# Edge-load and index start-up reordering, partial-tile gathers and scatters, deeper gather lead, and tail waits in the GNN message-passing kernel

A Trainium2 kernel in raw Bass, reviewed for correctness before it was run.

## The reference

~~~python
import numpy as np
import jax
import jax.numpy as jnp
def _softmax(x, axis=-1):
    return jax.nn.softmax(x, axis=axis)
def _gelu(x):
    return jax.nn.gelu(x, approximate=True)
def _silu(x):
    return jax.nn.silu(x)
def _sigmoid(x):
    return jax.nn.sigmoid(x)
def _layernorm(x, axis=-1, eps=1e-05):
    m = jnp.mean(x, axis=axis, keepdims=True)
    v = jnp.var(x, axis=axis, keepdims=True)
    return (x - m) / jnp.sqrt(v + eps)
def _scatter_add(tgt, idx, src, axis=0):
    return tgt.at[idx].add(src)
def _segment_sum(src, seg, n):
    return jax.ops.segment_sum(src, seg, n)
kernel_name = 'mk_gnn_resnorm_d1_gnn_r32_950bf6'
def setup_inputs(seed: int=0):
    np.random.seed(seed)
    _w = jnp.asarray
    def _rec_inputs():
        import jax
        import jax.numpy as jnp
        _gk = jax.random.key(seed)
        x = -0.000202 + 1 * jax.random.normal(jax.random.fold_in(_gk, 1), (50000, 128), jnp.float32)
        src = jax.random.randint(jax.random.fold_in(_gk, 2), (50000,), 0, 50000, jnp.int32)
        dst = jnp.minimum((50000 * jax.random.uniform(jax.random.fold_in(_gk, 3), (50000,)) ** 2.0).astype(jnp.int32), 49999)
        _o = jnp.argsort(dst, stable=True)
        src = src[_o]
        dst = dst[_o]
        edge_attr_3 = -0.000451519 + 1.00018 * jax.random.normal(jax.random.fold_in(_gk, 12), (50000, 3), jnp.float32)
        edge_weight = jax.random.uniform(jax.random.fold_in(_gk, 13), (50000,), jnp.float32, 0.0, 0.999998)
        return (x, src, dst, edge_attr_3, edge_weight)
    x, src, dst, edge_attr_3, edge_weight = _rec_inputs()
    def _L0_gnn_setup():
        import jax, jax.numpy as jnp
        import numpy as np
        N = 50000
        E = 25000
        MUL = 32
        NB = 8
        R_MAX = 1.0
        AVG = 16.0
        SQ3 = 3.0 ** 0.5
        def _radial_embedding(r):
            x = jnp.clip(r / R_MAX, 0.0, 1.0)
            centers = jnp.arange(NB, dtype=jnp.float32) / (NB - 1)
            sigma = 1.0 / (NB - 1)
            emb = jnp.exp(-0.5 * ((x[:, None] - centers[None, :]) / sigma) ** 2)
            emb = emb * NB ** 0.5 * (r <= R_MAX).astype(jnp.float32)[:, None]
            return emb
        key = jax.random.key(seed)
        k = jax.random.split(key, 12)
        inp = {'node_feats': jax.random.normal(k[0], (N, 4 * MUL), dtype=jnp.float32), 'edge_vec': jax.random.normal(k[1], (E, 3), dtype=jnp.float32), 'edge_length': jax.random.uniform(k[2], (E,), dtype=jnp.float32), 'senders': jax.random.randint(k[3], (E,), 0, N, dtype=jnp.int32), 'receivers': jax.random.randint(k[4], (E,), 0, N, dtype=jnp.int32), 'num_nodes': N, 'W_up0': jax.random.normal(k[5], (MUL, MUL), dtype=jnp.float32), 'W_up1': jax.random.normal(k[6], (MUL, MUL), dtype=jnp.float32), 'mlp_w0': jax.random.normal(k[7], (NB, 64), dtype=jnp.float32) / NB ** 0.5, 'mlp_b0': jnp.zeros((64,), dtype=jnp.float32), 'mlp_w1': jax.random.normal(k[8], (64, 64), dtype=jnp.float32) / 8.0, 'mlp_b1': jnp.zeros((64,), dtype=jnp.float32), 'mlp_w2': jax.random.normal(k[9], (64, 4 * MUL), dtype=jnp.float32) / 8.0, 'mlp_b2': jnp.zeros((4 * MUL,), dtype=jnp.float32), 'W_out0': jax.random.normal(k[10], (2 * MUL, MUL), dtype=jnp.float32), 'W_out1': jax.random.normal(k[11], (2 * MUL, MUL), dtype=jnp.float32)}
        return inp
    _L0_gnn_all = _L0_gnn_setup()
    _L0_gnn_in = {k: v for k, v in _L0_gnn_all.items() if k in ('W_up0', 'W_up1', 'mlp_w0', 'mlp_b0', 'mlp_w1', 'mlp_b1', 'mlp_w2', 'mlp_b2', 'W_out0', 'W_out1')}
    del _L0_gnn_all
    return {'x': x, 'src': src, 'dst': dst, 'edge_attr_3': edge_attr_3, 'edge_weight': edge_weight, 'L0_gnn_W_up0': _L0_gnn_in['W_up0'], 'L0_gnn_W_up1': _L0_gnn_in['W_up1'], 'L0_gnn_mlp_w0': _L0_gnn_in['mlp_w0'], 'L0_gnn_mlp_b0': _L0_gnn_in['mlp_b0'], 'L0_gnn_mlp_w1': _L0_gnn_in['mlp_w1'], 'L0_gnn_mlp_b1': _L0_gnn_in['mlp_b1'], 'L0_gnn_mlp_w2': _L0_gnn_in['mlp_w2'], 'L0_gnn_mlp_b2': _L0_gnn_in['mlp_b2'], 'L0_gnn_W_out0': _L0_gnn_in['W_out0'], 'L0_gnn_W_out1': _L0_gnn_in['W_out1']}
def reference(x, src, dst, edge_attr_3, edge_weight, L0_gnn_W_up0, L0_gnn_W_up1, L0_gnn_mlp_w0, L0_gnn_mlp_b0, L0_gnn_mlp_w1, L0_gnn_mlp_b1, L0_gnn_mlp_w2, L0_gnn_mlp_b2, L0_gnn_W_out0, L0_gnn_W_out1):
    import jax
    import jax.numpy as jnp
    def _L0_gnn_ref(node_feats, edge_vec, edge_length, senders, receivers, num_nodes, W_up0, W_up1, mlp_w0, mlp_b0, mlp_w1, mlp_b1, mlp_w2, mlp_b2, W_out0, W_out1):
        import jax, jax.numpy as jnp
        import numpy as np
        N = 50000
        E = 25000
        MUL = 32
        NB = 8
        R_MAX = 1.0
        AVG = 16.0
        SQ3 = 3.0 ** 0.5
        def _radial_embedding(r):
            x = jnp.clip(r / R_MAX, 0.0, 1.0)
            centers = jnp.arange(NB, dtype=jnp.float32) / (NB - 1)
            sigma = 1.0 / (NB - 1)
            emb = jnp.exp(-0.5 * ((x[:, None] - centers[None, :]) / sigma) ** 2)
            emb = emb * NB ** 0.5 * (r <= R_MAX).astype(jnp.float32)[:, None]
            return emb
        f32 = jnp.float32
        rhat = edge_vec / (jnp.linalg.norm(edge_vec, axis=-1, keepdims=True) + 1e-12)
        Y1 = SQ3 * rhat
        emb = _radial_embedding(edge_length)
        h = jax.nn.silu(emb @ mlp_w0 + mlp_b0)
        h = jax.nn.silu(h @ mlp_w1 + mlp_b1)
        w = (h @ mlp_w2 + mlp_b2).reshape(-1, 4, MUL)
        s = node_feats[:, :MUL]
        v = node_feats[:, MUL:].reshape(-1, MUL, 3)
        xs = s @ W_up0 / f32(MUL) ** 0.5
        xv = jnp.einsum('nmc,mk->nkc', v, W_up1) / f32(MUL) ** 0.5
        ss = xs[senders]
        vv = xv[senders]
        m0 = w[:, 0] * ss
        m1 = w[:, 1][:, :, None] * ss[:, :, None] * Y1[:, None, :]
        m2 = w[:, 2][:, :, None] * vv
        m3 = w[:, 3] * (jnp.einsum('emc,ec->em', vv, Y1) / SQ3)
        mid_s = jnp.concatenate([m0, m3], axis=1)
        mid_v = jnp.concatenate([m1, m2], axis=1)
        msg_s = jax.ops.segment_sum(mid_s, receivers, num_segments=num_nodes)
        msg_v = jax.ops.segment_sum(mid_v, receivers, num_segments=num_nodes)
        out_s = msg_s @ W_out0 / f32(2 * MUL) ** 0.5
        out_v = jnp.einsum('nmc,mk->nkc', msg_v, W_out1) / f32(2 * MUL) ** 0.5
        out = jnp.concatenate([out_s, out_v.reshape(-1, 3 * MUL)], axis=1)
        return out / max(AVG, 1e-08)
    x = _layernorm(x + _L0_gnn_ref(x, edge_attr_3, edge_weight, src, dst, 50000, L0_gnn_W_up0, L0_gnn_W_up1, L0_gnn_mlp_w0, L0_gnn_mlp_b0, L0_gnn_mlp_w1, L0_gnn_mlp_b1, L0_gnn_mlp_w2, L0_gnn_mlp_b2, L0_gnn_W_out0, L0_gnn_W_out1), axis=-1)
    return x
_drawn_inputs = setup_inputs
def setup_inputs(seed=0):
    import zlib
    import numpy as np
    out = dict(_drawn_inputs(seed))
    spreads = {'L0_gnn_mlp_b0': (0.0, 0.8), 'L0_gnn_mlp_b1': (0.0, 0.8), 'L0_gnn_mlp_b2': (0.0, 0.8)}
    factors = {'edge_attr_3': 3.121,
     'edge_weight': 3.14,
     'L0_gnn_W_up0': 3.032,
     'L0_gnn_W_up1': 2.972,
     'L0_gnn_W_out0': 4.398}
    for name, (base, spread) in spreads.items():
        noise = np.random.default_rng([zlib.crc32(name.encode()), seed]).standard_normal(out[name].shape)
        drawn = base * np.exp(spread * noise) if base else spread * noise
        out[name] = jnp.asarray(drawn.astype(out[name].dtype))
    for name, factor in factors.items():
        out[name] = (out[name] * factor).astype(out[name].dtype)
    return out
~~~

## The kernel before

This version passed the check below.

Parts that the change does not touch are left out, as marked.

~~~python
from contextlib import ExitStack
import concourse.bass as bass
from concourse import mybir
from concourse.alu_op_type import AluOpType as ALU
F32 = mybir.dt.float32
I32 = mybir.dt.int32
ACT = mybir.ActivationFunctionType
AX_X = mybir.AxisListType.X
P = 128
N = 50000
E = 50000
D = 128
MUL = 32
NB = 8
HID = 64
AVG = 16.0
EPS = 1e-5
G = 4
ROWE = G * P
UNITS = -(-E // ROWE)
FULL = E // ROWE
TILES = UNITS * G
PAIRS = UNITS // 2
LAG = 6
RING = 4
SRING = 8
STATS_AFTER = 4
NORM_AFTER = STATS_AFTER + 1
RATE = 3 / 4
FAR = 100.0
DENSE_FROM = 4
SPARE = (G + 1) * P
MIDW = 9 * MUL
ROWS = 13
CHUNK = P * ROWS
STEP = CHUNK - 6
CHUNKS = 30
REST_ROWS = 2
REST = P * REST_ROWS
PIECE = 625
PIECES = N // PIECE
PIECES_FIRST = 2
ROUNDS = 3
SSTEPS = 5 + 3 * ROUNDS
RSQRT_BITS = float(0x5f3759df)
assert UNITS % 2 == 0 and LAG <= SRING and (UNITS - 2) % SRING == 0 and UNITS <= P and FULL == UNITS - 1 and FULL >= 96
assert NORM_AFTER > STATS_AFTER and NORM_AFTER > RING // 2 and (UNITS - 2) % RING == 0 and CHUNKS % 2 == 0 and PIECES % 2 == 0 and N % PIECE == 0 and N - CHUNK - (CHUNKS - 1) * STEP in range(REST + 1)
def bass_gnn(nc, x, src, dst, edge_vec, edge_len, W_up0, W_up1, w0, b0, w1, b1, w2, b2, W_out0, W_out1, out):
    acc = nc.dram_tensor("acc", (N + SPARE, D), F32, kind="Internal").ap()
    ctx = ExitStack()
    with ctx:
        def sb(name, shape, dt=F32):
            return ctx.enter_context(nc.sbuf_tensor(name, shape, dt))
        def psum(name, shape):
            return ctx.enter_context(nc.psum_tensor(name, shape, F32))
        def sem(name):
            return ctx.enter_context(nc.semaphore(name))
        ident = sb("ident", [P, P])
        backward = sb("backward", [P, P])
        earlier = sb("earlier", [P, P])
        dump_row = sb("dump_row", [P, G], I32)
# ... lines 62 to 75 left out
        outw = sb("outw", [P, 2, 2 * MUL])
        src_raw = sb("src_raw", [UNITS, G, P], I32)
        dst_raw = sb("dst_raw", [UNITS, G, P], I32)
        src_rawf = sb("src_rawf", [UNITS, G, P])
        dst_rawf = sb("dst_rawf", [UNITS, G, P])
        len_raw = sb("len_raw", [UNITS, G, P])
        vec_raw = sb("vec_raw", [UNITS, G, P, 3])
        low_raw = sb("low_raw", [UNITS, G])
        high_raw = sb("high_raw", [UNITS, G])
# ... lines 85 to 94 left out
        final_int = sb("final_int", [1, PAIRS], I32)
        rising = sb("rising", [1, PAIRS])
        final = sb("final", [1, 1 + PAIRS])
        fresh = sb("fresh", [1, PAIRS])
        half_chunk = sb("half_chunk", [1, PAIRS])
        dense_orders = sb("dense_orders", [1, NORM_AFTER + PAIRS], I32)
        done_count = sb("done_count", [1, 3], I32)
        done_odd = sb("done_odd", [1, 3])
        done_half = sb("done_half", [1, 3], I32)
        dst_all = sb("dst_all", [P, UNITS, G])
        gap_all = sb("gap_all", [P, UNITS, G])
        index = sb("index", [P, UNITS, 2, G], I32)
        vec_all = sb("vec_all", [P, TILES, 3])
        vec_sq = sb("vec_sq", [P, TILES, 3])
# ... lines 109 to 112 left out
        basis_all = sb("basis_all", [P, TILES, NB])
        sender = sb("sender", [P, SRING, G, D])
        basis = sb("basis", [P, 2, G * NB])
        dst_now = sb("dst_now", [P, 2, G])
# ... lines 117 to 128 left out
        sumT = sb("sumT", [P, 2, G, 2, P])
        msg = sb("msg", [P, RING, G, D])
        total = sb("total", [P, 4, ROWS, D])
        normed = sb("normed", [P, 2, ROWS, D])
# ... lines 133 to 140 left out
        ps_hid = psum("ps_hid", [P, 4, P])
        ps_sT = psum("ps_sT", [P, G * P])
        ps_up = psum("ps_up", [P, G, D])
        ps_wts = psum("ps_wts", [P, G, D])
        ps_dst = psum("ps_dst", [P, G, P])
        ps_sum = [psum(f"ps_sum{r}", [P, 2, 2, P]) for r in range(2)]
        ps_msg = psum("ps_msg", [P, G, D])
        ps_src, ps_len, ps_low, ps_high = ps_sT[:, :].rearrange("p (i e) -> p i e", i=G), ps_wts, ps_msg, ps_hid
        ps_vec = [ps_up] + [a[:, :, :, :].rearrange("p i h e -> p (i h) e") for a in ps_sum]
        cleared = sem("cleared")
        consts = sem("consts")
        loaded = sem("loaded")
        edges_in = sem("edges_in")
        edges_f32 = sem("edges_f32")
        tile_ends = sem("tile_ends")
        planes = sem("planes")
        ends_ps = sem("ends_ps")
        act_planes = sem("act_planes")
        acc_init = [sem(f"acc_init{b}") for b in range(2)]
        spare_rows = sem("spare_rows")
        table_step = sem("table_step")
        scatter_tables = sem("scatter_tables")
        tables = sem("tables")
        dve_pre = sem("dve_pre")
        act_pre = sem("act_pre")
# ... lines 166 to 169 left out
        zeroed = sem("zeroed")
        index_in = sem("index_in")
        pool_passed = sem("pool_passed")
        sp_passed = sem("sp_passed")
# ... lines 174 to 196 left out
        sum_ready = [sem(f"sum_ready{r}") for r in range(2)]
        msg_ps = sem("msg_ps")
        msg_ready = sem("msg_ready")
        slot_done = [[sem(f"slot_done{b}_{i}") for i in range(G)] for b in range(2)]
        total_in = [sem(f"total_in{b}") for b in range(2)]
        stat_step = sem("stat_step")
        shift_ready = sem("shift_ready")
        stats_ready = sem("stats_ready")
        normed_ready = sem("normed_ready")
        stored = [sem(f"stored{b}") for b in range(2)]
        block = ctx.enter_context(nc.Block())
        WEIGHT_DMAS = 1 + 3 + G + 2 + 2 + 4 + 1 + 4
        def load_edges(engine, arrays):
            for to, v, w in arrays:
                flat = v if w == 1 else v.rearrange("e c -> (e c)")
                rows = to[:, :, :].rearrange("r q p -> r (q p)") if w == 1 else to[:, :, :, :].rearrange("r q p c -> r (q p c)")
                engine.dma_start(rows[0:96, :], flat[0:96 * ROWE * w].rearrange("(r e) -> r e", r=96)
                                 ).then_inc(edges_in, 16)
            engine.wait_ge(cleared, 4)
            for to, v, w in arrays:
                flat = v if w == 1 else v.rearrange("e c -> (e c)")
                rows = to[:, :, :].rearrange("r q p -> r (q p)") if w == 1 else to[:, :, :, :].rearrange("r q p c -> r (q p c)")
                for r0, r1 in ((96, FULL), (FULL, UNITS)):
                    n = (min(E, r1 * ROWE) - r0 * ROWE) * w
                    engine.dma_start(rows[r0:r1, 0:n // (r1 - r0)],
                                     flat[r0 * ROWE * w:r0 * ROWE * w + n].rearrange("(r e) -> r e", r=r1 - r0)
                                     ).then_inc(edges_in, 16)
        def column(v):
            return v.rearrange("(k a) -> k a", a=1)
        def wide(a, axis, n):
            a = a.unsqueeze(axis)
            shape = list(a.shape)
            shape[axis] = n
            return a.broadcast_to(shape)
        def turns(a, w):
            return a.rearrange("p (j w) (r q) -> p w q j r", w=2, r=2)[:, w]
        def row_tiles(a, w):
            return a[:, w:w + 3:2, 0:UNITS].rearrange("p q (j r) -> p q j r", r=2)
        @block.sync
        def _(sp):
            load_edges(sp, [(dst_raw, dst, 1), (vec_raw, edge_vec, 3)])
            sp.wait_ge(zeroed, 1)
            sp.dma_start(acc[N:N + SPARE, :].rearrange("(p k) d -> p k d", p=P), zeros[:, :, :]).then_inc(spare_rows, 16)
            def copy(h, b, waits=True):
                if waits:
                    sp.wait_ge(acc_init[b], 16 * h)
                    sp.sem_inc(sp_passed, 1)
                rows = bass.ds(N - PIECE - (2 * h + b) * PIECE, PIECE)
                to, of = (a[rows, :].rearrange("n d -> (n d)").rearrange("(p f) -> p f", p=P) for a in (acc, x))
                sp.dma_start(to, of).then_inc(acc_init[b], 16)
            for k in range(PIECES_FIRST):
                copy(k // 2, k % 2, waits=k >= 2)
            sp.wait_ge(consts, 1)
            sp.dma_start(up_raw[0:MUL, 0:MUL], W_up0).then_inc(loaded, 16)
            for c in range(3):
                rows = up_raw[MUL + c:MUL + c + 3 * (MUL - 1) + 1:3, MUL * (c + 1):MUL * (c + 2)]
                sp.dma_start(rows, W_up1).then_inc(loaded, 16)
            for i in range(G):
                sp.dma_start(mlp0_raw[NB * i:NB * (i + 1), i // 2, HID * (i % 2):HID * (i % 2 + 1)], w0
                             ).then_inc(loaded, 16)
            for s in range(2):
                half = slice(HID * s, HID * (s + 1))
                sp.dma_start(mlp1[half, half], w1).then_inc(loaded, 16)
                sp.dma_start(mlp2[half, s, :], w2).then_inc(loaded, 16)
# ... lines 261 to 263 left out
            for h in range(2):
                for k in range(2):
                    w = W_out0 if h == 0 and k == 0 else W_out1
                    sp.dma_start(out_raw[2 * MUL * k:2 * MUL * (k + 1), h, MUL * k:MUL * (k + 1)], w
                                 ).then_inc(loaded, 16)
# ... lines 269 to 274 left out
            def load(h, b):
                c = 2 * h + b
                sp.wait_ge(stats_ready, c + 1)
                sp.wait_ge(normed_ready, c + 1)
                sp.dma_start(total[:, bass.ds(2 * (h % 2) + b, 1), :, :].rearrange("p b r d -> p (b r d)"),
                             acc[bass.ds(N - CHUNK - c * STEP, CHUNK), :].rearrange("(p r) d -> p (r d)", p=P)
                             ).then_inc(total_in[b], 16)
            def landed(j):
                for i in range(G):
                    sp.wait_ge(slot_done[1][i], 16 * j + 32)
            def store(h, b):
# ... lines 286 to 288 left out
                sp.sem_inc(sp_passed, 1)
                sp.dma_start(out[bass.ds(N - CHUNK - c * STEP, CHUNK), :].rearrange("(p r) d -> p (r d)", p=P),
                             normed[:, b, :, :].rearrange("p r d -> p (r d)")).then_inc(stored[b], 16)
            def orders_of(at):
                order = sp.value_load(dense_orders[0:1, bass.ds(at, 1)], min_val=0, max_val=2 * CHUNKS - 2)
                return [(order // 4, b, (order // 2 if b else order) % 2) for b in range(2)]
            def pair(j, stores=True):
                if stores:
                    for h, b, now in orders_of(j + 1):
                        with sp.If(now):
                            store(h, b)
                for h, b, now in orders_of(j + NORM_AFTER):
                    with sp.If(now):
                        landed(j)
                        load(h, b)
            with sp.Fori(0, PAIRS - 1) as j:
                pair(j)
            pair(PAIRS - 1, stores=False)
            landed(PAIRS - 1)
            done = sp.value_load(done_count[0:1, 0:1], min_val=0, max_val=CHUNKS)
            half = sp.value_load(done_half[0:1, 0:1], min_val=0, max_val=CHUNKS // 2 - 1)
            with sp.If(done % 2):
                load(half, 1)
            with sp.If(CHUNKS // 2 - (done + 1) // 2):
                with sp.Fori((done + 1) // 2, CHUNKS // 2) as h:
                    for b in range(2):
                        load(h, b)
            sp.wait_ge(stats_ready, CHUNKS + 1)
            sp.wait_ge(normed_ready, CHUNKS + 1)
            sp.dma_start(total[:, CHUNKS % 4, 0:REST_ROWS, :].rearrange("p r d -> p (r d)"),
                         acc[0:REST, :].rearrange("(p r) d -> p (r d)", p=P)).then_inc(total_in[0], 16)
            for b in range(2):
                sp.wait_ge(stored[b], 16 * (CHUNKS // 2 + 2 - b))
        @block.gpsimd
        def _(pool):
            pool.memset(src_raw[96:UNITS, :, :], 0).then_inc(cleared, 1)
            pool.iota(dst_raw[96:UNITS, :, :], [[0, G], [1, P]], base=N + G * P, channel_multiplier=0).then_inc(cleared, 1)
            pool.memset(len_raw[96:UNITS, :, :], 0.0).then_inc(cleared, 1)
            pool.memset(vec_raw[96:UNITS, :, :, :], 0.0).then_inc(cleared, 1)
            pool.wait_ge(cleared, 4)
            pool.iota(dump_row[:, :], [[P, G]], base=N, channel_multiplier=1).then_inc(cleared, 1)
            for a in (up_raw[:, :], mlp0_raw[:, :, :], mlp1[:, :], mlp2[:, :, :]):
                pool.memset(a, 0.0)
            pool.memset(out_raw[:, :, :], 0.0).then_inc(consts, 1)
            for k in range(NB):
                pool.memset(minus_k[:, k:k + 1], float(-k))
            pool.memset(ident[:, :], 0.0)
            pool.memset(backward[:, :], 0.0)
            pool.iota(by_index[:, :], [[1, PAIRS]], base=0, channel_multiplier=0,
                      allow_small_or_imprecise_dtypes=True)
            pool.memset(final[:, :], 0.0)
            pool.memset(dense_orders[:, :], 0)
            pool.memset(meet[:, :, :], 0.0)
            for a in least:
                pool.memset(a[:, :], float(N))
            pool.memset(earlier[:, :], 1.0).then_inc(consts, 1)
            pool.wait_ge(consts, 2)
            pool.affine_select(out=ident[:, :], in_=ident[:, :], compare_op=ALU.not_equal, fill=1.0,
                               base=0, pattern=[[-1, P]], channel_multiplier=1).then_inc(consts, 1)
            pool.affine_select(out=backward[:, :], in_=backward[:, :], compare_op=ALU.not_equal, fill=1.0,
                               base=1 - UNITS, pattern=[[1, P]], channel_multiplier=1).then_inc(consts, 1)
            pool.affine_select(out=earlier[:, :], in_=earlier[:, :], compare_op=ALU.is_gt, fill=0.0,
                               base=0, pattern=[[-1, P]], channel_multiplier=1).then_inc(consts, 1)
            def landed(n):
                return slot_done[n // G % 2][n % G], 16 * (n // G // 2) + 32
            def here(u, i):
                return (slot_done[u][i], 16) if u < 2 else (gathered[u % 2][i], 16 * (u // 2))
            def gathers(u):
                if u >= SRING:
                    pool.wait_ge(senderT_ps, u - SRING + 1)
                for i in range(G):
                    if u >= 1:
                        pool.wait_ge(*here(u - 1, i))
                    pool.indirect_dma_start(sender[:, u % SRING, i, :], None, x,
                                            bass.IndirectOffsetOnAxis(ap=index[:, u, 0, i:i + 1], axis=0)
                                            ).then_inc(here(u, i)[0], 16)
            def scatters(v):
                order = pool.value_load(scatter_orders[0:1, v:v + 1], min_val=2, max_val=2 * PIECES - 1)
                pool.wait_ge(acc_init[0], 16 * (order // 4) + 16)
                pool.wait_ge(acc_init[1], 16 * ((order + 2) // 4))
                meets = order % 2
                pool.wait_ge(rows_ready, v + 1)
                pool.wait_ge(msg_ready, v + 1)
                for i in range(G):
                    n = G * v + i
                    if n >= 3:
                        pool.wait_ge(*landed(n - 3))
                    for of in (n - 2, n - 1) if i == 0 else (n - 1,):
                        if of >= 0:
                            to, count_after = landed(of)
                            pool.wait_ge(to, count_after - 16 + 16 * meets)
                    pool.sem_inc(pool_passed, 1)
                    pool.indirect_dma_start(acc, bass.IndirectOffsetOnAxis(ap=index[:, v, 1, i:i + 1], axis=0),
                                            msg[:, v % RING, i, :], None, compute_op=ALU.add
                                            ).then_inc(slot_done[v % 2][i], 16)
            pool.wait_ge(index_in, 1)
            for u in range(LAG):
                gathers(u)
            pool.wait_ge(spare_rows, 16)
            pool.wait_ge(scatter_tables, 1)
            for v in range(UNITS):
                if v + LAG < UNITS:
                    gathers(v + LAG)
                scatters(v)
        @block.tensor
        def _(pe):
            pe.wait_ge(consts, 5)
            pe.wait_ge(edges_f32, 1)
            pe.wait_ge(edges_in, 16 * 12)
            for a, to in ((src_rawf, ps_src), (dst_rawf, ps_dst), (len_raw, ps_len)):
                for q in range(G):
                    mm = pe.transpose(to[:, q, 0:UNITS], a[:, q, :], backward[0:UNITS, 0:UNITS])
                mm.then_inc(planes, 1)
            for c, to in enumerate(ps_vec):
                for q in range(G):
                    mm = pe.transpose(to[:, q, 0:UNITS], vec_raw[:, q, :, c], backward[0:UNITS, 0:UNITS])
                mm.then_inc(planes, 1)
            pe.wait_ge(tile_ends, 2)
            for a, to in ((low_raw, ps_low), (high_raw, ps_high)):
                for q in range(G):
                    mm = pe.transpose(to[0:1, q, 0:UNITS], a[:, q:q + 1], backward[0:UNITS, 0:UNITS])
                mm.then_inc(ends_ps, 1)
            pe.wait_ge(weights, 6)
            pe.wait_ge(act_planes, 4)
            pe.wait_ge(prepared, 3)
            pe.wait_ge(index_in, 1)
            pe.wait_ge(loaded, 16 * WEIGHT_DMAS)
            def turn(u, k):
# ... lines 417 to 428 left out
                for i in range(G):
                    if k < 2:
                        pe.wait_ge(slot_done[b][i], 16)
                    else:
                        pe.wait_ge(gathered[b][i], 8 * (u - b))
                    mm = pe.transpose(ps_sT[:, P * i:P * (i + 1)], sender[:, k % SRING, i, :], ident[:, :])
                mm.then_inc(senderT_ps, 1)
            def hidden0(u, k):
# ... lines 437 to 497 left out
                    project_out(u - 1, k - 1)
            turn(0, 0)
            for u in range(SRING):
                unit(u, u)
            with pe.Fori(1, (UNITS - 2) // SRING) as j:
                for k in range(SRING):
                    unit(SRING * j + k, SRING + k)
            unit(UNITS - 2, UNITS - 2)
            unit(UNITS - 1, UNITS - 1, following=False)
            unit(UNITS, UNITS, tail=True)
        @block.scalar
        def _(act):
            load_edges(act, [(src_raw, src, 1), (len_raw, edge_len, 1)])
            for b in range(2):
                act.dma_start(start[:, b:b + 1], column(b0)).then_inc(stored[b], 16)
            len_units = len_all[:, :].rearrange("p (v i) -> p v i", i=G)
            vec_units = vec_all[:, :, :].rearrange("p (v i) c -> p v i c", i=G)
            for k, (a, to) in enumerate([(ps_len, len_units)] + [(ps_vec[c], vec_units[:, :, :, c]) for c in range(3)]):
                act.wait_ge(planes, 3 + k)
                for w in range(2):
                    mm = act.copy(turns(to, w), row_tiles(a, w))
                mm.then_inc(act_planes, 1)
            act.wait_ge(dve_pre, 3)
            for k in range(NB):
                mm = act.activation(basis_all[:, :, k], len_clip[:, :], ACT.Square, scale=float(NB - 1),
# ... lines 523 to 532 left out
            for k in range(4):
                for h in range(2):
                    rows = slice(MUL * k, MUL * (k + 1))
                    y = 3 ** 0.5 if k == 2 or (k == 0 and h == 1) else 1.0
                    mm = act.mul(outw[rows, h, :], out_raw[rows, h, :], by * y)
                mm.then_inc(weights, 1)
            def stage(u, k):
                b = k % 2
                act.copy(basis[:, b, :].rearrange("p (i k) -> p i k", k=NB), basis_all[:, bass.ds(u * G, G), :])
                act.copy(dst_now[:, b, :], dst_all[:, bass.ds(u, 1), :].rearrange("p v i -> p (v i)")
                         ).then_inc(basis_staged, 1)
            def sums_out(v, k, r):
# ... lines 545 to 547 left out
            def msg_out(v, k):
                b = k % 2
                act.wait_ge(msg_ps, v + 1)
                slot = bass.ds(v % RING, 1)
                if k >= RING:
                    for i in range(G):
                        act.wait_ge(slot_done[b][i], 8 * (v - b) - 8 * RING + 32)
                act.copy(msg[:, slot, :, 0:MUL].rearrange("p s i k -> p (s i) k"), ps_msg[:, :, 0:MUL])
                act.copy(msg[:, slot, :, MUL:D].rearrange("p s i (k c) -> p (s i) c k", c=3),
                         ps_msg[:, :, MUL:D].rearrange("p i (c k) -> p i c k", c=3)).then_inc(msg_ready, 1)
            def turned(u, k, stage_next=True):
# ... lines 559 to 565 left out
            def silu0(u, k):
                act.wait_ge(hid0_ps, u + 1)
                act.activation(hid0[:, k % 2, :], ps_hid[:, 0:2, :].rearrange("p q e -> p (q e)"), ACT.Silu,
                               bias=bias0[:, :]).then_inc(hid0_ready, 1)
            def unit(u, k, tail=False, meanwhile=None):
                b = k % 2
                if not tail:
# ... lines 573 to 590 left out
            act.sem_inc(normed_ready, 4)
            def normalise(h, b, part, rows=ROWS, store=False):
                c = 2 * h + b
                if part == 0:
                    act.wait_ge(shift_ready, c + 1)
                    act.wait_ge(stored[b], 16 * h + 16)
                quarter = bass.ds(2 * (h % 2) + b, 1)
                half = (rows + 1) // 2
                for r in (range(half, rows) if part else range(half)):
                    mm = act.activation(normed[:, b, r, :],
                                        total[:, quarter, r, :].rearrange("p b d -> p (b d)"), ACT.Identity,
                                        scale=rstd[:, b, r:r + 1], bias=shift[:, b, r:r + 1])
                if part == 0:
                    return
                mm.then_inc(normed_ready, 1)
                if not store:
                    return
                act.wait_ge(normed_ready, c + 5)
                act.wait_ge(stored[1 - b], 16 * h + 16 + 16 * b)
                to = out[bass.ds(N - CHUNK - c * STEP, CHUNK) if rows == ROWS else slice(0, REST), :]
                act.dma_start(to.rearrange("(p r) d -> p (r d)", p=P),
                              normed[:, b, 0:rows, :].rearrange("p r d -> p (r d)")).then_inc(stored[b], 16)
            def pair(j, k):
                order = act.value_load(dense_orders[0:1, bass.ds(j, 1)], min_val=0, max_val=2 * CHUNKS - 2)
                for part in range(2):
                    def dense():
                        for b in range(2):
                            with act.If((order // 2 if b else order) % 2):
                                normalise(order // 4, b, part)
                    unit(2 * j + part, k + part, meanwhile=dense)
            stage(0, 0)
            stage(1, 1)
            turned(0, 0)
            first = RING // 2 + 1
            for u in range(2 * first):
                unit(u, u)
            act.wait_ge(tables, 1)
            with act.Fori(first, PAIRS - 2) as j:
                pair(j, 2 * first)
            for j in range(PAIRS - 2, PAIRS):
                pair(j, 2 * j)
            unit(UNITS, UNITS, tail=True)
            done = act.value_load(done_count[0:1, 2:3], min_val=0, max_val=CHUNKS)
            half = act.value_load(done_half[0:1, 2:3], min_val=0, max_val=CHUNKS // 2 - 1)
            with act.If(done % 2):
                for part in range(2):
                    normalise(half, 1, part, store=True)
            with act.If(CHUNKS // 2 - (done + 1) // 2):
                with act.Fori((done + 1) // 2, CHUNKS // 2) as h:
                    for b in range(2):
                        for part in range(2):
                            normalise(h, b, part, store=True)
            for part in range(2):
                normalise(CHUNKS // 2, 0, part, REST_ROWS, store=True)
        @block.vector
        def _(dve):
            dve.memset(zeros[:, :, :], 0.0).then_inc(zeroed, 1)
            dve.wait_ge(edges_in, 16 * 12)
            dve.tensor_copy(src_rawf[:, :, :], src_raw[:, :, :])
            dve.tensor_copy(dst_rawf[:, :, :], dst_raw[:, :, :]).then_inc(edges_f32, 1)
            dve.wait_ge(edges_f32, 1)
            dve.tensor_reduce(low_raw[:, :], dst_rawf[:, :, :], AX_X, ALU.min).then_inc(tile_ends, 1)
            dve.tensor_reduce(high_raw[:, :], dst_rawf[:, :, :], AX_X, ALU.max).then_inc(tile_ends, 1)
            dve.wait_ge(planes, 1)
            for w in range(2):
                mm = dve.tensor_copy(turns(index[:, 0:UNITS, 0, :], w), row_tiles(ps_src, w))
            mm.then_inc(index_in, 1)
            dve.wait_ge(planes, 2)
            for w in range(2):
                dve.tensor_copy(turns(dst_all[:, :, :], w), row_tiles(ps_dst, w)).then_inc(prepared, 1)
            dve.wait_ge(ends_ps, 2)
            for w in range(2):
                dve.tensor_scalar(turns(low[:, :, :], w), row_tiles(ps_high[0:1, :, :], w), -1.0, float(N - 1),
                                  ALU.mult, ALU.add)
                mm = dve.tensor_scalar(turns(high[:, :, :], w), row_tiles(ps_low[0:1, :, :], w), -1.0, float(N - 1),
                                       ALU.mult, ALU.add)
            mm.then_inc(prepared, 1)
            dve.wait_ge(act_planes, 4)
            dve.tensor_copy(dump_rowf[:, :], dump_row[:, :]).then_inc(dump_ready, 1)
            dve.wait_ge(prepared, 2)
            dve.wait_ge(dump_ready, 1)
            dve.tensor_tensor(gap_all[:, :, :], wide(dump_rowf[:, :], 1, UNITS), dst_all[:, :, :], ALU.subtract
                              ).then_inc(prepared, 1)
            dve.wait_ge(act_planes, 4)
            dve.tensor_scalar(len_clip[:, :], len_all[:, :], 0.0, 1.0, ALU.max, ALU.min).then_inc(dve_pre, 1)
            dve.tensor_scalar(beyond[:, :], len_all[:, :], 1.0, FAR, ALU.is_gt, ALU.mult).then_inc(dve_pre, 1)
            dve.wait_ge(dve_pre, 2)
            dve.tensor_tensor(len_clip[:, :], len_clip[:, :], beyond[:, :], ALU.add).then_inc(dve_pre, 1)
            dve.tensor_tensor(vec_sq[:, :, :], vec_all[:, :, :], vec_all[:, :, :], ALU.mult).then_inc(dve_pre, 1)
            dve.wait_ge(dve_pre, 4)
            dve.tensor_reduce(norm[:, :], vec_sq[:, :, :], AX_X, ALU.add).then_inc(dve_pre, 1)
            def directions():
                dve.wait_ge(act_pre, 3)
                dve.tensor_scalar(norm[:, :], norm[:, :], 1e-12, None, ALU.add).then_inc(dve_pre, 1)
                dve.wait_ge(dve_pre, 6)
                dve.reciprocal(norm[:, :], norm[:, :]).then_inc(dve_pre, 1)
# ... lines 687 to 695 left out
            def make_scatter_orders():
# ... lines 697 to 705 left out
                link(mm)
                link(dve.tensor_tensor(meet[:, 0, :], meet[:, 0, :], meet[:, 1, :], ALU.max))
                link(dve.tensor_reduce(meet_unit[:, :], meet[:, 0, :].rearrange("p (v i) -> p v i", i=G), AX_X, ALU.max))
                link(dve.tensor_reduce(pieces[:, :], high[:, :, :], AX_X, ALU.max))
                link(dve.tensor_scalar(piece_int[:, :], pieces[:, :], -(PIECE - 1) / 2, 1.0 / PIECE, ALU.add, ALU.mult))
                link(dve.tensor_copy(pieces[:, :], piece_int[:, :]))
                link(dve.tensor_scalar(pieces[:, :], pieces[:, :], 1.0, float(PIECES - 1), ALU.max, ALU.min))
                dve.scalar_tensor_tensor(out=scatter_orders[:, :], in0=pieces[:, :], scalar=2.0, in1=meet_unit[:, :],
                                         op0=ALU.mult, op1=ALU.add).then_inc(scatter_tables, 1)
            def make_dense_orders():
                link(dve.tensor_reduce(least[0][:, 0:UNITS], low[:, :, :], AX_X, ALU.min))
                link(dve.tensor_copy(least[1][:, 0:UNITS], least[0][:, 1:UNITS + 1]))
                now, reach = 1, 1
                link(dve.tensor_scalar(least[0][:, 0:UNITS], least[1][:, 0:UNITS], float(N), None, ALU.min))
                now = 0
                while reach < UNITS:
                    link(dve.tensor_tensor(least[1 - now][:, 0:UNITS], least[now][:, 0:UNITS],
                                           least[now][:, reach:UNITS + reach], ALU.min))
                    now, reach = 1 - now, 2 * reach
                by_pair = least[now][:, 0:UNITS].rearrange("p (j b) -> p j b", b=2)[:, :, 1]
                link(dve.tensor_scalar(final_int[:, :], by_pair, -(STEP - 1) / 2 - (CHUNK - STEP), 1.0 / STEP, ALU.add, ALU.mult))
                link(dve.tensor_copy(rising[:, :], final_int[:, :]))
                link(dve.tensor_scalar(rising[:, :], rising[:, :], float(CHUNKS), 0.0, ALU.min, ALU.max))
# ... lines 729 to 753 left out
                dve.scalar_tensor_tensor(out=dense_orders[:, NORM_AFTER:NORM_AFTER + PAIRS], in0=half_chunk[:, :],
                                         scalar=4.0, in1=fresh[:, :], op0=ALU.mult, op1=ALU.add).then_inc(tables, 1)
                dve.wait_ge(tables, 1)
            make_scatter_orders()
# ... lines 758 to 771 left out
            def receiver_rows(u, k, step):
                b = k % 2
                if step == 0:
                    dve.wait_ge(counted, u + 1)
                    dve.scalar_tensor_tensor(out=rowf[:, b, :], in0=count[:, b, :], scalar=1.0,
                                             in1=gap_all[:, bass.ds(u, 1), :].rearrange("p v i -> p (v i)"),
                                             op0=ALU.min, op1=ALU.mult).then_inc(rowf_ready, 1)
                else:
                    dve.wait_ge(rowf_ready, u + 1)
                    dve.tensor_tensor(index[:, bass.ds(u, 1), 1, :].rearrange("p s i -> p (s i)"),
                                      rowf[:, b, :], dst_all[:, bass.ds(u, 1), :].rearrange("p v i -> p (v i)"),
                                      ALU.add).then_inc(rows_ready, 1)
            def products(u, k):
                b = k % 2
# ... lines 786 to 797 left out
                dve.wait_ge(wts_ps, u + 1)
                dve.tensor_tensor(w, ps_wts[:, :, :], wide(bias2[:, :], 1, G), ALU.add).then_inc(wts_ready, 1)
                dve.wait_ge(wts_ready, u + 1)
                dve.tensor_tensor(md[:, :, 8 * MUL:9 * MUL], w[:, :, MUL:2 * MUL], s, ALU.mult
# ... lines 802 to 811 left out
            def unit(u, k, following=True):
                products(u, k)
                if following:
                    equal_receivers(u + 1, k + 1)
            def moments(h, b, rows=ROWS):
                c = 2 * h + b
                quarter = bass.ds(2 * (h % 2) + b, 1)
# ... lines 819 to 821 left out
                mm.then_inc(stats_ready, 1)
            def statistics(h, b, rows=ROWS):
                c = 2 * h + b
                st = stats[:, 0:rows, :]
# ... lines 826 to 833 left out
                dve.scalar_tensor_tensor(out=gs, in0=hg, scalar=0.25, in1=hg, op0=ALU.mult, op1=ALU.mult)
                dve.tensor_scalar(vr, vr, 1.0 / D, EPS, ALU.mult, ALU.add).then_inc(stat_step, 1)
                dve.wait_ge(stat_step, step + 2)
                dve.tensor_tensor(vr, vr, gs, ALU.add).then_inc(stat_step, 1)
                dve.wait_ge(stat_step, step + 3)
                dve.tensor_scalar(bt, vr.bitcast(I32), 1, None, ALU.logical_shift_right).then_inc(stat_step, 1)
                dve.wait_ge(stat_step, step + 4)
                dve.wait_ge(normed_ready, c + 3)
                dve.tensor_scalar(rs.bitcast(I32), bt, -1.0, RSQRT_BITS, ALU.mult, ALU.add).then_inc(stat_step, 1)
                for k in range(ROUNDS):
                    dve.wait_ge(stat_step, step + 5 + 3 * k)
# ... lines 845 to 882 left out
_INS = ['x', 'src', 'dst', 'edge_attr_3', 'edge_weight', 'L0_gnn_W_up0', 'L0_gnn_W_up1', 'L0_gnn_mlp_w0',
        'L0_gnn_mlp_b0', 'L0_gnn_mlp_w1', 'L0_gnn_mlp_b1', 'L0_gnn_mlp_w2', 'L0_gnn_mlp_b2', 'L0_gnn_W_out0',
        'L0_gnn_W_out1']
def kernel(**inputs):
# ... lines 887 to 892 left out
    for name in _INS:
        a = _np.ascontiguousarray(inputs[name])
        arrays[f"in_{name}_dram"] = a
        args.append(nc.dram_tensor(f"in_{name}_dram", a.shape, _mybir.dt.from_np(a.dtype), kind="ExternalInput").ap())
    args.append(nc.dram_tensor("out_0_dram", (N, D), F32, kind="ExternalOutput").ap())
# ... lines 898 to 901 left out
~~~

## The change

The change shortens the start-up path to the first gather. The `src` edges get their own load, clear, cast and transpose chain, so `index` is ready before the other edge arrays arrive. Gathers run seven units ahead instead of six, and the two tiles past the end of the edge list move only the rows they need, over a zeroed `sender`. At the tail, the sync engine waits for the last scatters only just before a load that reads `acc`.

~~~diff
--- before.py
+++ after.py
@@ -20,9 +20,9 @@
 UNITS = -(-E // ROWE)
 FULL = E // ROWE
 TILES = UNITS * G
 PAIRS = UNITS // 2
-LAG = 6
+LAG = 7
 RING = 4
 SRING = 8
 STATS_AFTER = 4
 NORM_AFTER = STATS_AFTER + 1
@@ -149,8 +149,13 @@
         ps_vec = [ps_up] + [a[:, :, :, :].rearrange("p i h e -> p (i h) e") for a in ps_sum]
         cleared = sem("cleared")
         consts = sem("consts")
         loaded = sem("loaded")
+        src_cleared = sem("src_cleared")
+        partial_cleared = sem("partial_cleared")
+        src_in = sem("src_in")
+        src_f32 = sem("src_f32")
+        backward_ready = sem("backward_ready")
         edges_in = sem("edges_in")
         edges_f32 = sem("edges_f32")
         tile_ends = sem("tile_ends")
         planes = sem("planes")
@@ -205,37 +210,42 @@
         normed_ready = sem("normed_ready")
         stored = [sem(f"stored{b}") for b in range(2)]
         block = ctx.enter_context(nc.Block())
         WEIGHT_DMAS = 1 + 3 + G + 2 + 2 + 4 + 1 + 4
-        def load_edges(engine, arrays):
-            for to, v, w in arrays:
-                flat = v if w == 1 else v.rearrange("e c -> (e c)")
-                rows = to[:, :, :].rearrange("r q p -> r (q p)") if w == 1 else to[:, :, :, :].rearrange("r q p c -> r (q p c)")
-                engine.dma_start(rows[0:96, :], flat[0:96 * ROWE * w].rearrange("(r e) -> r e", r=96)
-                                 ).then_inc(edges_in, 16)
-            engine.wait_ge(cleared, 4)
-            for to, v, w in arrays:
-                flat = v if w == 1 else v.rearrange("e c -> (e c)")
-                rows = to[:, :, :].rearrange("r q p -> r (q p)") if w == 1 else to[:, :, :, :].rearrange("r q p c -> r (q p c)")
-                for r0, r1 in ((96, FULL), (FULL, UNITS)):
-                    n = (min(E, r1 * ROWE) - r0 * ROWE) * w
-                    engine.dma_start(rows[r0:r1, 0:n // (r1 - r0)],
-                                     flat[r0 * ROWE * w:r0 * ROWE * w + n].rearrange("(r e) -> r e", r=r1 - r0)
-                                     ).then_inc(edges_in, 16)
+        def load_main(engine, to, v, w, landed):
+            flat = v if w == 1 else v.rearrange("e c -> (e c)")
+            rows = to[:, :, :].rearrange("r q p -> r (q p)") if w == 1 else to[:, :, :, :].rearrange("r q p c -> r (q p c)")
+            engine.dma_start(rows[0:96, :], flat[0:96 * ROWE * w].rearrange("(r e) -> r e", r=96)).then_inc(landed, 16)
+        def load_end(engine, to, v, w, landed):
+            flat = v if w == 1 else v.rearrange("e c -> (e c)")
+            rows = to[:, :, :].rearrange("r q p -> r (q p)") if w == 1 else to[:, :, :, :].rearrange("r q p c -> r (q p c)")
+            for r0, r1 in ((96, FULL), (FULL, UNITS)):
+                n = (min(E, r1 * ROWE) - r0 * ROWE) * w
+                engine.dma_start(rows[r0:r1, 0:n // (r1 - r0)],
+                                 flat[r0 * ROWE * w:r0 * ROWE * w + n].rearrange("(r e) -> r e", r=r1 - r0)
+                                 ).then_inc(landed, 16)
         def column(v):
             return v.rearrange("(k a) -> k a", a=1)
         def wide(a, axis, n):
             a = a.unsqueeze(axis)
             shape = list(a.shape)
             shape[axis] = n
             return a.broadcast_to(shape)
+        def rows_of(u, i):
+            r, q = i // 2, 2 * (i % 2) + u % 2
+            left = E - (UNITS - 1 - 2 * (u // 2) - r) * ROWE - q * P
+            return max(16, min(P, left))
         def turns(a, w):
             return a.rearrange("p (j w) (r q) -> p w q j r", w=2, r=2)[:, w]
         def row_tiles(a, w):
             return a[:, w:w + 3:2, 0:UNITS].rearrange("p q (j r) -> p q j r", r=2)
         @block.sync
         def _(sp):
-            load_edges(sp, [(dst_raw, dst, 1), (vec_raw, edge_vec, 3)])
+            for to, v, w in ((dst_raw, dst, 1), (vec_raw, edge_vec, 3)):
+                load_main(sp, to, v, w, edges_in)
+            sp.wait_ge(cleared, 3)
+            for to, v, w in ((dst_raw, dst, 1), (vec_raw, edge_vec, 3)):
+                load_end(sp, to, v, w, edges_in)
             sp.wait_ge(zeroed, 1)
             sp.dma_start(acc[N:N + SPARE, :].rearrange("(p k) d -> p k d", p=P), zeros[:, :, :]).then_inc(spare_rows, 16)
             def copy(h, b, waits=True):
                 if waits:
@@ -303,38 +313,43 @@
                         load(h, b)
             with sp.Fori(0, PAIRS - 1) as j:
                 pair(j)
             pair(PAIRS - 1, stores=False)
-            landed(PAIRS - 1)
             done = sp.value_load(done_count[0:1, 0:1], min_val=0, max_val=CHUNKS)
             half = sp.value_load(done_half[0:1, 0:1], min_val=0, max_val=CHUNKS // 2 - 1)
             with sp.If(done % 2):
+                landed(PAIRS - 1)
                 load(half, 1)
             with sp.If(CHUNKS // 2 - (done + 1) // 2):
+                landed(PAIRS - 1)
                 with sp.Fori((done + 1) // 2, CHUNKS // 2) as h:
                     for b in range(2):
                         load(h, b)
             sp.wait_ge(stats_ready, CHUNKS + 1)
             sp.wait_ge(normed_ready, CHUNKS + 1)
+            landed(PAIRS - 1)
             sp.dma_start(total[:, CHUNKS % 4, 0:REST_ROWS, :].rearrange("p r d -> p (r d)"),
                          acc[0:REST, :].rearrange("(p r) d -> p (r d)", p=P)).then_inc(total_in[0], 16)
             for b in range(2):
                 sp.wait_ge(stored[b], 16 * (CHUNKS // 2 + 2 - b))
         @block.gpsimd
         def _(pool):
-            pool.memset(src_raw[96:UNITS, :, :], 0).then_inc(cleared, 1)
+            pool.memset(backward[:, :], 0.0).then_inc(backward_ready, 1)
             pool.iota(dst_raw[96:UNITS, :, :], [[0, G], [1, P]], base=N + G * P, channel_multiplier=0).then_inc(cleared, 1)
+            pool.wait_ge(backward_ready, 1)
+            pool.affine_select(out=backward[:, :], in_=backward[:, :], compare_op=ALU.not_equal, fill=1.0,
+                               base=1 - UNITS, pattern=[[1, P]], channel_multiplier=1).then_inc(backward_ready, 1)
             pool.memset(len_raw[96:UNITS, :, :], 0.0).then_inc(cleared, 1)
             pool.memset(vec_raw[96:UNITS, :, :, :], 0.0).then_inc(cleared, 1)
-            pool.wait_ge(cleared, 4)
+            pool.memset(sender[:, 0:2, 1, :], 0.0).then_inc(partial_cleared, 1)
+            pool.wait_ge(cleared, 3)
             pool.iota(dump_row[:, :], [[P, G]], base=N, channel_multiplier=1).then_inc(cleared, 1)
             for a in (up_raw[:, :], mlp0_raw[:, :, :], mlp1[:, :], mlp2[:, :, :]):
                 pool.memset(a, 0.0)
             pool.memset(out_raw[:, :, :], 0.0).then_inc(consts, 1)
             for k in range(NB):
                 pool.memset(minus_k[:, k:k + 1], float(-k))
             pool.memset(ident[:, :], 0.0)
-            pool.memset(backward[:, :], 0.0)
             pool.iota(by_index[:, :], [[1, PAIRS]], base=0, channel_multiplier=0,
                       allow_small_or_imprecise_dtypes=True)
             pool.memset(final[:, :], 0.0)
             pool.memset(dense_orders[:, :], 0)
@@ -344,10 +359,8 @@
             pool.memset(earlier[:, :], 1.0).then_inc(consts, 1)
             pool.wait_ge(consts, 2)
             pool.affine_select(out=ident[:, :], in_=ident[:, :], compare_op=ALU.not_equal, fill=1.0,
                                base=0, pattern=[[-1, P]], channel_multiplier=1).then_inc(consts, 1)
-            pool.affine_select(out=backward[:, :], in_=backward[:, :], compare_op=ALU.not_equal, fill=1.0,
-                               base=1 - UNITS, pattern=[[1, P]], channel_multiplier=1).then_inc(consts, 1)
             pool.affine_select(out=earlier[:, :], in_=earlier[:, :], compare_op=ALU.is_gt, fill=0.0,
                                base=0, pattern=[[-1, P]], channel_multiplier=1).then_inc(consts, 1)
             def landed(n):
                 return slot_done[n // G % 2][n % G], 16 * (n // G // 2) + 32
@@ -358,10 +371,11 @@
                     pool.wait_ge(senderT_ps, u - SRING + 1)
                 for i in range(G):
                     if u >= 1:
                         pool.wait_ge(*here(u - 1, i))
-                    pool.indirect_dma_start(sender[:, u % SRING, i, :], None, x,
-                                            bass.IndirectOffsetOnAxis(ap=index[:, u, 0, i:i + 1], axis=0)
+                    rows = slice(0, rows_of(u, i))
+                    pool.indirect_dma_start(sender[rows, u % SRING, i, :], None, x,
+                                            bass.IndirectOffsetOnAxis(ap=index[rows, u, 0, i:i + 1], axis=0)
                                             ).then_inc(here(u, i)[0], 16)
             def scatters(v):
                 order = pool.value_load(scatter_orders[0:1, v:v + 1], min_val=2, max_val=2 * PIECES - 1)
                 pool.wait_ge(acc_init[0], 16 * (order // 4) + 16)
@@ -377,11 +391,13 @@
                         if of >= 0:
                             to, count_after = landed(of)
                             pool.wait_ge(to, count_after - 16 + 16 * meets)
                     pool.sem_inc(pool_passed, 1)
-                    pool.indirect_dma_start(acc, bass.IndirectOffsetOnAxis(ap=index[:, v, 1, i:i + 1], axis=0),
-                                            msg[:, v % RING, i, :], None, compute_op=ALU.add
+                    rows = slice(0, rows_of(v, i))
+                    pool.indirect_dma_start(acc, bass.IndirectOffsetOnAxis(ap=index[rows, v, 1, i:i + 1], axis=0),
+                                            msg[rows, v % RING, i, :], None, compute_op=ALU.add
                                             ).then_inc(slot_done[v % 2][i], 16)
+            pool.wait_ge(partial_cleared, 1)
             pool.wait_ge(index_in, 1)
             for u in range(LAG):
                 gathers(u)
             pool.wait_ge(spare_rows, 16)
@@ -391,12 +407,15 @@
                     gathers(v + LAG)
                 scatters(v)
         @block.tensor
         def _(pe):
-            pe.wait_ge(consts, 5)
-            pe.wait_ge(edges_f32, 1)
-            pe.wait_ge(edges_in, 16 * 12)
+            pe.wait_ge(backward_ready, 2)
+            pe.wait_ge(src_f32, 1)
             for a, to in ((src_rawf, ps_src), (dst_rawf, ps_dst), (len_raw, ps_len)):
+                if a is dst_rawf:
+                    pe.wait_ge(consts, 4)
+                    pe.wait_ge(edges_f32, 1)
+                    pe.wait_ge(edges_in, 16 * 9)
                 for q in range(G):
                     mm = pe.transpose(to[:, q, 0:UNITS], a[:, q, :], backward[0:UNITS, 0:UNITS])
                 mm.then_inc(planes, 1)
             for c, to in enumerate(ps_vec):
@@ -506,9 +525,14 @@
             unit(UNITS - 1, UNITS - 1, following=False)
             unit(UNITS, UNITS, tail=True)
         @block.scalar
         def _(act):
-            load_edges(act, [(src_raw, src, 1), (len_raw, edge_len, 1)])
+            load_main(act, src_raw, src, 1, src_in)
+            act.wait_ge(src_cleared, 1)
+            load_end(act, src_raw, src, 1, src_in)
+            load_main(act, len_raw, edge_len, 1, edges_in)
+            act.wait_ge(cleared, 3)
+            load_end(act, len_raw, edge_len, 1, edges_in)
             for b in range(2):
                 act.dma_start(start[:, b:b + 1], column(b0)).then_inc(stored[b], 16)
             len_units = len_all[:, :].rearrange("p (v i) -> p v i", i=G)
             vec_units = vec_all[:, :, :].rearrange("p (v i) c -> p v i c", i=G)
@@ -643,19 +667,21 @@
             for part in range(2):
                 normalise(CHUNKS // 2, 0, part, REST_ROWS, store=True)
         @block.vector
         def _(dve):
+            dve.memset(src_raw[96:UNITS, :, :], 0).then_inc(src_cleared, 1)
             dve.memset(zeros[:, :, :], 0.0).then_inc(zeroed, 1)
-            dve.wait_ge(edges_in, 16 * 12)
-            dve.tensor_copy(src_rawf[:, :, :], src_raw[:, :, :])
+            dve.wait_ge(src_in, 16 * 3)
+            dve.tensor_copy(src_rawf[:, :, :], src_raw[:, :, :]).then_inc(src_f32, 1)
+            dve.wait_ge(planes, 1)
+            for w in range(2):
+                mm = dve.tensor_copy(turns(index[:, 0:UNITS, 0, :], w), row_tiles(ps_src, w))
+            mm.then_inc(index_in, 1)
+            dve.wait_ge(edges_in, 16 * 9)
             dve.tensor_copy(dst_rawf[:, :, :], dst_raw[:, :, :]).then_inc(edges_f32, 1)
             dve.wait_ge(edges_f32, 1)
             dve.tensor_reduce(low_raw[:, :], dst_rawf[:, :, :], AX_X, ALU.min).then_inc(tile_ends, 1)
             dve.tensor_reduce(high_raw[:, :], dst_rawf[:, :, :], AX_X, ALU.max).then_inc(tile_ends, 1)
-            dve.wait_ge(planes, 1)
-            for w in range(2):
-                mm = dve.tensor_copy(turns(index[:, 0:UNITS, 0, :], w), row_tiles(ps_src, w))
-            mm.then_inc(index_in, 1)
             dve.wait_ge(planes, 2)
             for w in range(2):
                 dve.tensor_copy(turns(dst_all[:, :, :], w), row_tiles(ps_dst, w)).then_inc(prepared, 1)
             dve.wait_ge(ends_ps, 2)
@@ -665,8 +691,9 @@
                 mm = dve.tensor_scalar(turns(high[:, :, :], w), row_tiles(ps_low[0:1, :, :], w), -1.0, float(N - 1),
                                        ALU.mult, ALU.add)
             mm.then_inc(prepared, 1)
             dve.wait_ge(act_planes, 4)
+            dve.wait_ge(cleared, 4)
             dve.tensor_copy(dump_rowf[:, :], dump_row[:, :]).then_inc(dump_ready, 1)
             dve.wait_ge(prepared, 2)
             dve.wait_ge(dump_ready, 1)
             dve.tensor_tensor(gap_all[:, :, :], wide(dump_rowf[:, :], 1, UNITS), dst_all[:, :, :], ALU.subtract
~~~

## The check

The check is the build for the chip, then a run in the instruction-level simulator with its race detector on. The run must end, and the outputs must be finite and agree with the reference within bounds. The ways it can end:

A. it passes
B. a data race: two accesses to the same memory (SBUF, PSUM or DRAM) that nothing orders, a PSUM bank conflict among them
C. a semaphore race: a wait that different increments can meet, or an increment or clear that is not ordered with a wait and can change what the wait sees
D. deadlock or hang: instructions wait on each other for ever, whether the build finds the cycle, the simulator stops, or the run times out
E. NaN or inf turns up in an output or on the way
F. wrong values: finite, but they differ from the reference by more than the check allows
G. a read of memory that was never written or still holds another tile's data, or an access out of bounds
H. the build refuses the kernel: no space, an operand or instruction that the hardware rules do not allow, or a check of the builder such as low-precision accumulation
I. the chip stops the program with an error

## The review, before the run

The numbers are UNITS = 98, FULL = 97, PAIRS = 49. Raw row 97 holds 336 edges.

**Semaphore totals after the split.**
- `edges_in` gets three DMAs each for `dst_raw` and `vec_raw` from SP and three for `len_raw` from ACT. That is 9, matching both `16 * 9` waits.
- `src_in` gets 3, matching `16 * 3`.
- `cleared` now counts the `dst_raw` iota and the `len_raw` and `vec_raw` memsets, which makes 3. The `dump_row` iota makes 4, and Pool issues it only after its own `wait_ge(cleared, 3)`. No other increment can meet the SP and ACT waits for 3.
- `consts` loses the `backward` increment and ends at 4, and PE waits for 4.
- `backward_ready` goes 1, wait, 2, and PE waits for 2.
- A stale `consts` 5, `cleared` 5 or `edges_in` 16*12 in the parts not shown would hang. The visible ones are all updated, and the old code had little need of others.

**Start-up cycle.** DVE casts `src_rawf` and then waits `planes` 1. PE reaches that with only `backward_ready` 2 and `src_f32` 1. DVE then casts `dst_rawf`, which PE awaits through `edges_f32`. Pool reaches `index_in` after its own set-up. No cycle.

**Order on cleared tails.**
- The DVE memset of `src_raw[96:UNITS]` goes through `src_cleared` to ACT's `load_end`, then `src_in`, then the DVE cast.
- The tails of `dst_raw`, `len_raw` and `vec_raw` are ordered by `cleared` 3 ahead of the end DMAs, then by `edges_in`.
- `planes` 1 no longer implies the Pool constants. DVE uses only edge data before `planes` 2, and `planes` 2 follows `consts` 4. ACT starts from `planes` 3. `dump_row` has an explicit `wait_ge(cleared, 4)`.

**PSUM.** `ps_src` shares `ps_sT`. PE writes it, DVE reads it after `planes` 1, and the first `turn` rewrites it only after PE's `index_in` wait. The `dst` transposes go to another bank and also wait `edges_f32`, which DVE raises after the index copies.

**Partial tiles.** `rows_of` inverts `turns`/`row_tiles`: raw row is 97 - 2(u//2) - i//2, raw tile is 2(i%2) + u%2.
- u=0, i=1: left = 336 - 256 = 80.
- u=1, i=1: left = 336 - 384 = -48, raised to 16.
- Every other tile gives 128; for example u=1, i=0 has 208 left and u=1, i=3 has 464.

Exactly the two short tiles are zeroed by `sender[:, 0:2, 1, :]`, so `turn` reads no unwritten rows. Pool's `wait_ge(partial_cleared, 1)` orders the memset before the gathers, and `slot_done` carries that order to PE. Units 8 and 9 refill those slots with 128 rows.

Dropped scatter rows hold only padding, whose receivers are N+512+p, distinct in the tile and outside the output. The equal-receiver sums of real rows 0 to 79 keep their representative inside 0 to 79. The 16 scattered padding rows use valid spare rows. Each DMA still adds 16 to its semaphore.

**LAG 7 over SRING 8.** Step v issues `gathers(v + 7)` into slot (v-1)%8 and waits `senderT_ps` >= v, so `turn(v-1)` has finished reading. Only old scatters can hold PE back: `msg_out` needs the scatter four units earlier, already issued by Pool. DVE statistics for pair j need scatter 2j-7, behind `gathers(2j)`, which needs `turn(2j-8)`. That is long past. Gather (u,i) still waits for (u-1,i), so semaphore counts stay ordered and no more DMAs are in flight.

**Tail on SP.** Both conditional loads and the final `acc[0:REST]` load keep `landed(PAIRS - 1)` in front of them. `done_count` belongs to the scheduling tables rather than the scatters, so reading it earlier should be safe if SP's `tables` wait is in the hidden lines.

**Space and rules.** No buffers are added, only five semaphores. The DVE memset starts at partition 96, a quadrant boundary. Values change only in padding, with finite zeros.

The least trusted place is the renumbered `consts`/`cleared`/`edges_in` counts against waits not shown. Next is the short indirect DMA (80 and 16 rows).

Chances: A 86%, B 4%, C 2%, D 3%, E 1%, F 1%, G 1%, H 1%, I 1%.

Forecast: A.

## The result

The version failed with a data race.

~~~text
RaceCondition: Serialization hazard (Pool instruction with Q7 core 6 writing SBUF partitions 96-111 then Pool instruction with Q7 core 0 writing SBUF partitions 96-111): the earlier instruction is Pool instruction #5 and engine Pool is only synchronized with Pool instructions through #4 when the current instruction issues; two Q7 cores both reading, or both writing, the same 16 SBUF partitions at the same time can corrupt data and hang the Pool engine (seen on trn2 hardware). Make the Pool engine wait for the earlier instruction's completion before it issues the current one.
Earlier instruction:
I-556 :  PL Memset out=[dt.float32@backward_set:[[128, 128], [1, 128]]] mode=Const constant=0  update:S[backward_ready]++1
Current instruction:
I-557 :  PL Iota out=[dt.int32@dst_raw_set+49152:[[512, 2], [1, 512]]] pattern=[[0, 4], [1, 128]] base=50512 channel_multiplier=0  update:S[cleared]++1
~~~

## The repair

A later version passed the same check. Against the failing version:

~~~diff
--- before.py
+++ after.py
@@ -328,26 +328,27 @@
             sp.wait_ge(normed_ready, CHUNKS + 1)
             landed(PAIRS - 1)
             sp.dma_start(total[:, CHUNKS % 4, 0:REST_ROWS, :].rearrange("p r d -> p (r d)"),
                          acc[0:REST, :].rearrange("(p r) d -> p (r d)", p=P)).then_inc(total_in[0], 16)
             for b in range(2):
                 sp.wait_ge(stored[b], 16 * (CHUNKS // 2 + 2 - b))
         @block.gpsimd
         def _(pool):
             pool.memset(backward[:, :], 0.0).then_inc(backward_ready, 1)
-            pool.iota(dst_raw[96:UNITS, :, :], [[0, G], [1, P]], base=N + G * P, channel_multiplier=0).then_inc(cleared, 1)
             pool.wait_ge(backward_ready, 1)
             pool.affine_select(out=backward[:, :], in_=backward[:, :], compare_op=ALU.not_equal, fill=1.0,
                                base=1 - UNITS, pattern=[[1, P]], channel_multiplier=1).then_inc(backward_ready, 1)
+            pool.wait_ge(backward_ready, 2)
+            pool.iota(dst_raw[96:UNITS, :, :], [[0, G], [1, P]], base=N + G * P, channel_multiplier=0).then_inc(cleared, 1)
             pool.memset(len_raw[96:UNITS, :, :], 0.0).then_inc(cleared, 1)
             pool.memset(vec_raw[96:UNITS, :, :, :], 0.0).then_inc(cleared, 1)
+            pool.wait_ge(cleared, 3)
             pool.memset(sender[:, 0:2, 1, :], 0.0).then_inc(partial_cleared, 1)
-            pool.wait_ge(cleared, 3)
             pool.iota(dump_row[:, :], [[P, G]], base=N, channel_multiplier=1).then_inc(cleared, 1)
             for a in (up_raw[:, :], mlp0_raw[:, :, :], mlp1[:, :], mlp2[:, :, :]):
                 pool.memset(a, 0.0)
             pool.memset(out_raw[:, :, :], 0.0).then_inc(consts, 1)
             for k in range(NB):
                 pool.memset(minus_k[:, k:k + 1], float(-k))
             pool.memset(ident[:, :], 0.0)
             pool.iota(by_index[:, :], [[1, PAIRS]], base=0, channel_multiplier=0,
                       allow_small_or_imprecise_dtypes=True)
~~~

## Which parts matter

Each of these was run through the same check:

- only the part of the repair at lines 337 to 337 (from `pool.iota(dst_raw[96:UNITS, :, :], [[0, G], [1, P]], base=N + G * P, c`) of the failing version: failed with a data race, as before
- only the part of the repair at lines 341 to 344 (from `pool.memset(len_raw[96:UNITS, :, :], 0.0).then_inc(cleared, 1)`) of the failing version: failed with a data race, as before

## Why

The fault is the order of the first instructions in the Pool block. `pool.memset(backward[:, :], 0.0)` covers all 128 partitions. Directly behind it, with no wait, comes `pool.iota(dst_raw[96:UNITS, :, :], ...)`, which covers partitions 96 and 97 only.

The two write different tensors, so no byte overlaps. The hazard lies in which Q7 core serves which partitions. The message has core 6 writing partitions 96-111 for the memset (16 × 6 = 96), but core 0 writing them for the iota. A core's share is therefore evidently counted from the instruction's first partition.

The Trainium skill's GPSIMD Engine Reference says that a core may start the next Pool instruction while other cores still work on the previous one. Core 0, done with its 16 partitions of `backward`, may start the iota on 96-111 while core 6 is still writing there. Pool is "only synchronized with Pool instructions through #4", and the memset is #5.

The old order avoided this. Its first four Pool instructions all started at partition 96, so core 0 served each. `pool.wait_ge(cleared, 4)` then stood before the first instruction over 128 partitions, the `dump_row` iota.

The change broke that grouping in three more places, by the same count:

- The `affine_select` of `backward` (core 6 on 96-111) follows the iota (core 0). Its wait, `backward_ready` 1, covers only the memset.
- The `len_raw` memset (core 0) follows the `affine_select` (core 6) with no wait.
- The memset of `sender[:, 0:2, 1, :]` (core 6) follows the `len_raw` and `vec_raw` memsets (core 0). The wait for `cleared` 3 comes only after it.

The repair restores the grouping. The iota moves behind the `affine_select`, and the added `pool.wait_ge(backward_ready, 2)` stands between them. The iota and the two memsets then run together on core 0. `pool.wait_ge(cleared, 3)` moves up, so all three finish before the `sender` memset. That memset and the `dump_row` iota both start at partition 0, so each core keeps its own partitions and they need no wait between them.

The waits are on completion semaphores, so this cures the overlap and does not merely silence the check.

Each part alone still raced. With only the part at lines 341 to 344, the iota is still behind the `backward` memset. With only the part at line 337, a switch without a wait remains. Which one depends on where the inserted lines were counted: the `affine_select` against the `len_raw` memset, or the memsets against the `sender` memset. The messages of those two runs are not shown, so the exact pairs are not settled.

The repair leaves `LAG`, `rows_of`, the split edge loads and the tail waits as they were, and that version passed. They have no part in the fault. Whether waits added in place, without moving the iota, would also pass is not run.

## On a chip

It could do harm: the tool message says that such a pair "can corrupt data and hang the Pool engine (seen on trn2 hardware)". That Pool instructions do not hold the cores back for each other rests on the GPSIMD page cited above. No chip run of this kernel is shown, so how often it would strike is open.

## The review in hindsight

The review forecast A and gave B 4%. The step that came nearest the fault is "`backward_ready` goes 1, wait, 2, and PE waits for 2." The count is right, but it passed over the instruction between the first increment and the wait: the `dst_raw` iota, issued with nothing between it and the memset.

Pool was in effect treated as one in-order engine. Its instructions were checked against other engines, and "Pool's `wait_ge(partial_cleared, 1)` orders the memset before the gathers" looked at later DMAs, but nothing in the review asks which Q7 core serves which partitions from one Pool instruction to the next.

The code showed the mix of start partitions before any run. `backward[:, :]` spans partitions 0-127, while `dst_raw[96:UNITS, :, :]` starts at 96. The old block kept all its partition-96 instructions together in front of a wait, and the new one mixes the two kinds. The GPSIMD page states that consecutive Pool instructions are no barrier between cores. Its example is a stale read, and it gives core k the partitions 16k to 16k+15, which can be read as fixed ownership. The hazard of two writes to different bytes, and the counting of cores from the start partition, are stated by the tool message and not by that page. The mixing of start partitions with no wait was still the place to stop.

The review's remark that the DVE memset starts on a quadrant boundary is right, but it looked at a start partition on DVE and not on Pool. None of the lines needed was left out.

## What to carry to other kernels

When GPSIMD instructions are reordered, list the start partition and the span of each in issue order. A wait that looks like a hand-over to another engine may also be the only thing separating two such groups, so check both sides of it before moving instructions across it. Grouping instructions of one start partition keeps the number of waits small.
